# A change to a kernel

A Trainium2 kernel in raw Bass. Each change is traced through the code before it is run; then its result is given, and at the end why.

## The inputs

From the reference program:

~~~python
kernel_name = 'mk_xattn_ffn_d1_seqx_r4_6dcad5'
~~~

The reference program's inputs, by name, type and shape:

~~~text
x: float32 [4, 512, 512]
ctx_512: float32 [4, 512, 128]
L0_xattn_W0: float32 [8, 128, 64]
L0_xattn_a_self0: float32 [8, 64]
L0_xattn_a_neigh0: float32 [8, 64]
L0_xattn_b0: float32 [8, 64]
L0_xattn_W1: float32 [8, 512, 64]
L0_xattn_a_self1: float32 [8, 64]
L0_xattn_a_neigh1: float32 [8, 64]
L0_xattn_b1: float32 [8, 64]
L0_ffn_router_w: float32 [32, 512]
L0_ffn_e_bias: float32 [32]
L0_ffn_W_gate: float32 [32, 512, 256]
L0_ffn_W_up: float32 [32, 512, 256]
L0_ffn_W_down: float32 [32, 256, 512]
L0_ffn_shared_gate: float32 [512, 512]
L0_ffn_shared_up: float32 [512, 512]
L0_ffn_shared_down: float32 [512, 512]
~~~

## The kernel

This version passes the check below. Parts that the changes do not touch are left out, as marked.

~~~python
import concourse.bass as bass
from concourse import mybir
from contextlib import ExitStack
GRAPHS, SEQ, D = 4, 512, 512
P = 128
TPG = SEQ // P
TILES = GRAPHS * TPG
TOKENS = GRAPHS * SEQ
F_IN, HEADS, F_OUT = 128, 8, 64
F_HID = HEADS * F_OUT
KC = D // P
EXPERTS, GROUPS, GSIZE, TOP_GROUPS, TOP_K = 32, 8, 4, 3, 4
INNER = 256
IC = INNER // P
CAP = 80
ROW = D + EXPERTS
SCALE = 2.5
# ... lines 18 to 31 stand in the diff
LOGIT_FACTOR = 4.1
ROUNDING = 160000.0
def xattn_moe(nc, x, ctx_in, W0, a_self0, a_neigh0, b0, W1, a_self1, a_neigh1, b1,
              router_w, e_bias, W_gate, W_up, W_down, shared_gate, shared_up, shared_down, out):
    f32, u32, f32r = mybir.dt.float32, mybir.dt.uint32, mybir.dt.float32r
    ALU = mybir.AluOpType
# ... lines 38 to 40 left out
    out_rows = out.rearrange("g s d -> (g s) d")
    ctx_rows = ctx_in.rearrange("g s f -> (g s) f")
    idx_dram = [nc.dram_tensor(f"idx_dram{g}", (SEQ, 1), u32).ap() for g in range(GRAPHS)]
    rows_dram = nc.dram_tensor("rows_dram", (TOKENS, ROW), f32).ap()
    att_dram = [nc.dram_tensor(f"att_dram{g}", (SEQ + 1, D), f32).ap() for g in range(GRAPHS)]
    es = ExitStack()
    with es:
        def sb(name, shape, dt=f32):
            return es.enter_context(nc.sbuf_tensor(name, shape, dt))
        def sem(name):
            return es.enter_context(nc.semaphore(name))
        def over(name, shape, at, dt=f32):
            return nc.alloc_sbuf_tensor_at(name, shape, dt, offset=at)
# ... lines 54 to 61 left out
        at_gT = nc.sbuf_base
        gT = sb("gT", [P, 2, KC, D], f32r)
        uT = sb("uT", [P, 2, KC, D], f32r)
        at_dT = nc.sbuf_base
        dT = sb("dT", [P, 2, KC, D], f32r)
        at_ring = nc.sbuf_base
        ring = sb("ring", [P, 3, 3072])
        at_w = nc.sbuf_base
        wts = sb("wts", [P, 2, KC + 1, F_HID], f32r)
        at_hT = nc.sbuf_base
# ... lines 72 to 74 left out
        sg = sb("sg", [P, 2, SEQ])
        at_xn = nc.sbuf_base
        xn = sb("xn", [P, TPG, D])
        xn_odd = over("xn_odd", [P, TPG, D], at_ring)
        xns = [xn, xn_odd, xn, xn_odd]
        w_raw = over("w_raw", [P, KC + 1, F_HID], at_w + 4 * (KC + 1) * F_HID)
        w1_raw = over("w1_raw", [P, HEADS, KC, F_OUT], at_w + 4 * (KC + 1) * F_HID)
        w1_low_parts = over("w1_low_parts", [P, HEADS, KC, F_OUT], at_w + 4 * (KC + 1) * F_HID, f32r)
# ... lines 83 to 91 left out
        b1raw = over("b1raw", [P, F_HID], at_hT + 4 * 6 * SEQ)
# ... lines 93 to 99 left out
        h1T = [over(f"h1T{i}", [P, 2, KC, SEQ], at_ring + 4 * 2 * KC * SEQ * i, f32r) for i in range(2)]
        ctxT = [over(f"ctxT{i}", [P, 2, SEQ], at, f32r) for i, at in
                enumerate((at_ring + 4 * 4 * KC * SEQ, at_xn + 4 * 2 * D))]
        nb = over("nb", [P, 2, SEQ], at_hT)
        eb = over("eb", [P, 2, SEQ], at_hT + 4 * 2 * SEQ)
        tb = over("tb", [P, 2, SEQ], at_hT + 4 * 4 * SEQ)
        e2 = over("e2", [P, 2, SEQ], at_hT + 4 * 6 * SEQ)
        f2 = over("f2", [P, TPG, SEQ], at_th)
        absw = over("absw", [P, KC + 1, F_HID], at_dT, f32r)
# ... lines 109 to 112 left out
        normed_high_low = [over(f"normed{i}", [P, 2 * 2 * KC * SEQ], at, f32r) for i, at in enumerate((at_room, at_xs))]
# ... lines 114 to 116 left out
        ob = room[:, 0:TPG * D].rearrange("p (t d) -> p t d", t=TPG)
# ... lines 118 to 123 left out
        minus_one = sb("minus_one", [P, 1])
# ... lines 125 to 132 left out
        tok = sb("tok", [CAP, EXPERTS], u32)
        PAIR = 2 * TPG
        at = [0]
        def in_w(name, parts, *dims, dt=f32):
# ... lines 137 to 140 left out
            return over(name, [parts, *dims], at_w + at[0] - n, dt)
        rth = in_w("rth", P, GRAPHS, TPG, EXPERTS)
        S = in_w("S", P, PAIR, EXPERTS)
# ... lines 144 to 146 left out
        rgm = in_w("rgm", P, PAIR, 8)
        den = in_w("den", P, PAIR)
        sel = in_w("sel", P, TILES, EXPERTS)
        wd = in_w("wd", P, TILES, EXPERTS)
        kk1 = in_w("kk1", P, CAP)
        kk = in_w("kk", EXPERTS, CAP)
# ... lines 153 to 166 stand in the diff
        ld_sh = [sem(f"ld_sh{i}") for i in range(4)]
        ld_w0, ld_b0, ld_w1, ld_b1 = sem("ld_w0"), sem("ld_b0"), sem("ld_w1"), sem("ld_b1")
        ld_eb, ld_chk = sem("ld_eb"), sem("ld_chk")
        ld_gate_up = [sem(f"ld_gate_up{i}") for i in range(RING)]
        ld_down = [sem(f"ld_down{i}") for i in range(RING)]
        consts, ones_ready, ones_stored = sem("consts"), sem("ones_ready"), sem("ones_stored")
        top_done, idx_done, idxg_ready = sem("top_done"), sem("idx_done"), sem("idxg_ready")
        idx_stored = [sem(f"idx_stored{g}") for g in range(GRAPHS)]
        idx2_ready = [sem(f"idx2_ready{g}") for g in range(GRAPHS)]
# ... lines 176 to 182 left out
        x1_ready = [sem(f"x1_ready{g}") for g in range(GRAPHS)]
        dve = sem("dve")
        bn_done = sem("bn_done")
        ve_ready, pow_ready, ln_ready, xn_ready = sem("ve_ready"), sem("pow_ready"), sem("ln_ready"), sem("xn_ready")
        rows_x = [[sem(f"rows_x{i}{t}") for t in range(TPG)] for i in range(2)]
        rows_w = sem("rows_w")
        r_full, r_act, sel_ready, wd_ready = sem("r_full"), sem("r_act"), sem("sel_ready"), sem("wd_ready")
        x1_stored = [sem(f"x1_stored{g}") for g in range(GRAPHS)]
# ... lines 191 to 198 stand in the diff
        groups = ("T0", "T1", "W00", "W01", "T2", "T3", "CS", "W02", "RW", "BN1", "W03", "BN2", "W10", "W11", "W12",
                  "W13", "W20", "W21", "X0", "X1", "X2", "X3", "W22", "W23", "X4", "X5", "X6", "X7", "X8", "X9",
                  "X10", "X11", "L0", "L1", "X12", "X13", "X14", "X15", "L2", "L3", "SEL", "MERGE", "TOK", "EXP")
        GROUP = {step: i for i, step in enumerate(groups)}
        QUIET = 14
        split_groups = [GROUP[f"T{g}"] for g in range(GRAPHS)] + [GROUP[f"W{i}{c}"] for i in range(3) for c in range(KC)]
        split_groups += [GROUP["RW"]] + [GROUP[f"X{n}"] for n in range(TILES)]
        low_no = {n: i for i, n in enumerate(sorted(split_groups))}
# ... lines 207 to 232 stand in the diff
            return bank[6 + use_no[u] % 2]
        def out_read(u):
            kind, n = u
            if kind == "B":
# ... lines 237 to 244 stand in the diff
            return ring_at[e % RING][:, 1024:2048].rearrange("p (c i) -> p c i", c=KC)
        def ring_down(e):
            return ring_at[e % RING][:, 2048:3072].rearrange("p (c d) -> p c d", c=IC)
        arow = sb("arow", [P, 2, 2, KC])
        sums = sb("sums", [P, 2, KC])
# ... lines 250 to 300 left out
        def slow_sync(sp):
            stores = 0
            sp.wait_ge(tp_free, QUIET)
            sp.wait_ge(tp_low, sum(n < QUIET for n in low_no))
            sp.wait_ge(l1_full, TILES)
            with sp.Fori(0, TILES) as i:
                sp.dma_start(g_x, x_rows[bass.ds(i * P, P), :]).then_inc(g_load, 16)
                held(sp, g_dve, i * DVE_M + DVE_M)
                sp.dma_start(mask_dram[bass.ds(i * P, P), :], g_e).then_inc(g_store, 16)
                held(sp, g_store, i * 16 + 16)
            dve, stores, act = TILES * DVE_M, TILES * 16, 0
            for layer in range(2):
# ... lines 313 to 318 left out
                with sp.Fori(0, TILES) as i:
                    src = ctx_rows if layer == 0 else hid_dram[0]
                    sp.dma_start(g_x[:, 0:src.shape[1]], src[bass.ds(i * P, P), :]).then_inc(g_load, 16)
                    held(sp, g_act, i * ACT_F + (act + ACT_F))
                    sp.dma_start(sn_dram[:, bass.ds(i * P, P)], g_snT).then_inc(g_store, 16)
                    sp.dma_start(feat_dram[bass.ds(i * P, P), :], g_feat).then_inc(g_store, 16)
                    held(sp, g_store, i * 32 + (stores + 32))
                act, dve, stores = act + TILES * ACT_F, dve + TILES * DVE_F, stores + TILES * 32
                with sp.Fori(0, GRAPHS) as g:
                    with sp.Fori(0, TPG) as t:
                        with sp.Fori(0, HEADS) as h:
                            i = g * (TPG * HEADS) + t * HEADS + h
                            rows = g * SEQ + t * P
                            sp.dma_start(g_mask, mask_dram[bass.ds(rows, P), :]).then_inc(g_load, 16)
                            sp.dma_start(g_neigh, sn_dram[bass.ds(h + HEADS, 1), bass.ds(g * SEQ, SEQ)]
                                         .to_broadcast([P, SEQ])).then_inc(g_load, 16)
                            sp.dma_start(g_self, sn_dram[bass.ds(h, 1), bass.ds(rows, P)].rearrange("a p -> p a"),
                                         allow_slow_non_contiguous=True).then_inc(g_load, 16)
                            sp.dma_start(g_f, feat_dram[bass.ds(g * SEQ, SEQ), bass.ds(h * F_OUT, F_OUT)]
                                         .rearrange("(c p) o -> p c o", p=P)).then_inc(g_load, 16)
                            sp.dma_start(g_b, a_pair[layer][2][bass.ds(h, 1), :].to_broadcast([P, F_OUT])).then_inc(g_load, 16)
                            held(sp, g_dve, i * DVE_S + (dve + DVE_S))
                            sp.dma_start(hid_dram[layer][bass.ds(rows, P), bass.ds(h * F_OUT, F_OUT)], g_h).then_inc(g_store, 16)
# ... lines 342 to 346 left out
            sp.wait_ge(idxg_ready, GRAPHS)
            for g in range(GRAPHS):
# ... lines 349 to 353 left out
            for g in range(GRAPHS):
# ... lines 355 to 357 left out
        def slow_pool(pool):
# ... lines 359 to 361 left out
            for g in range(GRAPHS):
                pool.wait_ge(idx2_ready[g], 16 * TPG)
            pool.wait_ge(g_done, 1)
            pool.iota(ix2[:, :].rearrange("p (g t) -> p g t", g=GRAPHS), [[SEQ, GRAPHS], [1, TPG]], base=0,
                      channel_multiplier=TPG).then_inc(g_pool, 1)
            pool.wait_ge(g_pool, TILES + 1)
            for t in range(TILES):
                pool.indirect_dma_start(
                    out=xs[:, t, :], out_offset=None, in_=hid_dram[1],
                    in_offset=bass.IndirectOffsetOnAxis(ap=ix2[:, t:t + 1], axis=0),
                    compute_op=ALU.add).then_inc(g_added, 16)
# ... lines 373 to 375 left out
            for t in range(TPG * EARLY):
                pool.indirect_dma_start(
                    out=xs[:, t, :], out_offset=None, in_=att_dram[t // TPG],
                    in_offset=bass.IndirectOffsetOnAxis(ap=ix2[:, t:t + 1], axis=0),
                    compute_op=ALU.add).then_inc(g_added, 16)
            pool.wait_ge(g_added, 16 * (TILES + TPG * EARLY))
            pool.sem_inc(g_settled)
        def slow_vector(v):
# ... lines 384 to 386 left out
            with v.Fori(0, TILES) as i:
# ... lines 388 to 391 left out
                step(v.tensor_scalar(g_ve, g_mv[:, 1:2], EPS, None, ALU.add), n + 3)
# ... lines 393 to 395 left out
                step(v.tensor_scalar(g_r, g_r, -0.5, 1.5, ALU.mult, ALU.add), n + 6)
                step(v.tensor_tensor(g_r, g_r, g_r0, ALU.mult), n + 7)
                step(v.tensor_scalar(g_tmp, g_x, g_mv[:, 0:1], g_r, ALU.subtract, ALU.mult), n + 8)
                step(v.tensor_scalar(g_p, g_tmp, -1.0, 1.0, ALU.mult, ALU.add), n + 9)
                step(v.tensor_scalar(g_e, g_p, MASK, None, ALU.mult), n + 10)
            dve, loads, act, pe = TILES * DVE_M, TILES * 16, 0, 0
            for layer in range(2):
# ... lines 403 to 412 left out
                with v.Fori(0, S_ROUNDS) as i:
# ... lines 414 to 417 left out
                    step(v.tensor_tensor(g_e, g_p, g_mask, ALU.add), n + 2)
                    step(v.reduce_max(g_max, g_e, axis=AX.X), n + 3)
# ... lines 420 to 423 left out
                    step(v.scalar_tensor_tensor(g_z, bank[1][:, 0:F_OUT], g_sum, g_b, ALU.mult, ALU.add), n + 6)
                    v.wait_ge(g_act, i * ACT_S + (act + 4))
                    step(v.tensor_scalar(g_ez, g_ez, 1.0, -1.0, ALU.min, ALU.add), n + 7)
                    step(v.scalar_tensor_tensor(g_h, g_z, 0.0, g_ez, ALU.max, ALU.add), n + 8)
                dve, pe, act, loads = dve + S_ROUNDS * DVE_S, pe + S_ROUNDS * PE_S, act + S_ROUNDS * ACT_S, loads + S_ROUNDS * 80
            v.wait_ge(g_settled, 1)
        def slow_scalar(act_e):
            act, pe, dve, loads = 0, 0, TILES * DVE_M, TILES * 16
            for layer in range(2):
                kc = 1 if layer == 0 else KC
                with act_e.Fori(0, TILES) as i:
                    act_e.wait_ge(g_pe, i * PE_F + (pe + 1))
                    act_e.activation(g_xT[:, 0:kc, :], bank[0][:, 0:kc * P].rearrange("p (c n) -> p c n", c=kc), ACT.Copy).then_inc(g_act, 1)
                    act_e.wait_ge(g_pe, i * PE_F + (pe + 3))
                    act_e.activation(g_snT, bank[0][0:2 * HEADS, 0:P], ACT.Copy).then_inc(g_act, 1)
                dve, pe, act, loads = dve + TILES * DVE_F, pe + TILES * PE_F, act + TILES * ACT_F, loads + TILES * 16
                with act_e.Fori(0, S_ROUNDS) as i:
                    act_e.wait_ge(g_load, i * 80 + (loads + 80))
                    act_e.activation(g_e, g_neigh, ACT.Identity, bias=g_self).then_inc(g_act, 1)
                    act_e.wait_ge(g_dve, i * DVE_S + (dve + 4))
                    act_e.activation(g_tmp, g_e, ACT.Exp, bias=g_max, accum_out=g_sum).then_inc(g_act, 1)
                    act_e.wait_ge(g_pe, i * PE_S + (pe + 1))
                    act_e.activation(g_pT, bank[0][:, :], ACT.Copy).then_inc(g_act, 1)
# ... lines 447 to 449 left out
        def slow_tensor(pe_e):
            act, pe, dve, loads = 0, 0, TILES * DVE_M, TILES * 16
            pe_e.wait_ge(tp_free, QUIET)
            pe_e.wait_ge(tp_low, sum(n < QUIET for n in low_no))
# ... lines 454 to 488 left out
        def _(sp):
# ... lines 490 to 496 left out
            def store_x1(g):
                sp.wait_ge(x1_ready[g], 16 * TPG)
                sp.dma_start(out[g].rearrange("(p t) d -> p t d", p=P),
                             xs[:, TPG * g:TPG * g + TPG, :]).then_inc(x1_stored[g], 16)
# ... lines 501 to 505 left out
            def store_weights(g):
                sp.wait_ge(wd_ready, g // 2 + 1)
                sp.dma_start(rows_dram[SEQ * g:SEQ * g + SEQ, D:ROW].rearrange("(p t) e -> p t e", p=P),
                             wd[:, TPG * g:TPG * g + TPG, :]).then_inc(rows_w, 16)
            def load_out(g):
                if g:
                    sp.wait_ge(whole_stored[g - 1], 16)
                else:
                    sp.wait_ge(gu_full, hidden_no["S", KC - 1] + 1)
                sp.wait_ge(x1_stored[g], 16)
                sp.dma_start(ob, out[g].rearrange("(p t) d -> p t d", p=P)).then_inc(ld_out[g], 16)
            def store_whole(g):
                sp.wait_ge(d_ready, TPG * (g + 1))
                sp.dma_start(out[g].rearrange("(p t) d -> p t d", p=P), ob).then_inc(whole_stored[g], 16)
            def load_gate_up(e):
                sp.dma_start(ring_gate(e), W_gate[e].rearrange("(p c) i -> p c i", c=KC)).then_inc(ld_gate_up[e % RING], 16)
                sp.dma_start(ring_up(e), W_up[e].rearrange("(p c) i -> p c i", c=KC)).then_inc(ld_gate_up[e % RING], 16)
            def load_down(e):
                sp.dma_start(ring_down(e), W_down[e].rearrange("(c p) d -> p c d", p=P)).then_inc(ld_down[e % RING], 16)
# ... lines 525 to 532 left out
            for g in range(GRAPHS):
# ... lines 534 to 541 left out
            for i, a in enumerate((a_self0, a_neigh0, a_self1, a_neigh1)):
# ... lines 543 to 556 left out
            load_gate_up(1)
            load_down(1)
# ... lines 559 to 561 left out
            load_gate_up(2)
            load_down(2)
# ... lines 564 to 566 left out
            load_out(0)
            for n in range(3 * TPG, 4 * TPG):
                store_rows(n)
            sp.wait_ge(tp_full, GROUP["X15"] + 1)
            for t in range(TPG):
                sp.wait_ge(rows_x[1][t], 32)
            load_gate_up(0)
            load_down(0)
# ... lines 575 to 581 stand in the diff
                store_weights(g)
# ... lines 583 to 588 stand in the diff
                    load_gate_up(e)
                if e > RING:
                    sp.wait_ge(down_low, e - RING)
                    load_down(e - 1)
        @block.gpsimd
        def _(pool):
# ... lines 595 to 603 left out
            def index_twice(g):
                pool.wait_ge(idx_stored[g], 16)
                for t in range(TPG * g, TPG * g + TPG):
                    pool.indirect_dma_start(
                        out=ix2[:, t:t + 1], out_offset=None, in_=idx_dram[g],
                        in_offset=bass.IndirectOffsetOnAxis(ap=ixg[:, t:t + 1], axis=0)).then_inc(idx2_ready[g], 16)
            def add_attention(g):
                pool.wait_ge(idx2_ready[g], 16 * TPG)
                pool.wait_ge(ones_stored, 16 * GRAPHS)
# ... lines 613 to 615 left out
                for t in range(TPG * g, TPG * g + TPG):
                    pool.indirect_dma_start(
                        out=xs[:, t, :], out_offset=None, in_=att_dram[g],
                        in_offset=bass.IndirectOffsetOnAxis(ap=ix2[:, t:t + 1], axis=0),
                        compute_op=ALU.add).then_inc(x1_ready[g], 16)
# ... lines 621 to 628 left out
            def gather(e):
                if e >= XRING:
                    pool.wait_ge(*out_read(("Y", e - XRING)))
                pool.indirect_dma_start(
                    out=xg[e % XRING][:, :], out_offset=None, in_=rows_dram,
                    in_offset=bass.IndirectOffsetOnAxis(ap=tok[:, e:e + 1], axis=0)).then_inc(xg_ready[e % XRING], 16)
            def order_keys(g):
                pool.wait_ge(pow_ready, GRAPHS)
                pool.wait_ge(tp_full, GROUP["X11"] + 1)
                pool.wait_ge(rows_x[0][0], 32)
# ... lines 639 to 658 stand in the diff
            index_twice(0)
            add_attention(0)
            store_indices(1)
            store_indices(2)
            index_twice(1)
            index_twice(2)
# ... lines 665 to 674 left out
            power(3)
            for n in range(0, 4):
                order_keys(n)
            for t in range(TPG):
                pool.wait_ge(rows_x[0][t], 32)
# ... lines 680 to 694 stand in the diff
            act.wait_ge(b1_ready, 1)
            act.activation(warm[:, :], minus_one[0:1, :], ACT.Exp)
            def evac(n, dst, width=512, parts=P, shape=None, func=ACT.Copy):
                act.wait_ge(tp_full, n + 1)
                src = bank[n % 2][0:parts, 0:width]
# ... lines 700 to 706 left out
            def first_high():
                act.wait_ge(ld_w0, 16)
                act.activation(w0(HIGH), w_raw[:, KC, :], ACT.Copy).then_inc(w_high, 1)
            def second_high(c):
                act.wait_ge(ld_w1, 16)
                act.activation(w1(HIGH, c), w1_raw[:, :, c, :], ACT.Copy).then_inc(w_high, 1)
# ... lines 713 to 715 left out
            def column_sums_out():
                act.wait_ge(tp_full, GROUP["CS"] + 1)
                act.activation(sums[:, :, :], bank[GROUP["CS"] % 2][:, 0:4 * KC].rearrange("p (b n two) -> p b n two", b=2, two=2)[:, :, :, 0],
                               ACT.Copy).then_inc(tp_free, 1)
# ... lines 720 to 728 left out
            def below(n):
# ... lines 730 to 733 left out
                act.activation(nb[:, n % 2, :], bank[2 + c][:, :], ACT.Relu, bias=b0n[:, c:c + 1],
                               scale=-1.0).then_inc(n_ready, 1)
            def exponent(n):
# ... lines 737 to 739 left out
                act.activation(eb[:, n % 2, :], nb[:, n % 2, :], ACT.Exp, scale=-1.0).then_inc(e_ready, 1)
            def hidden_high(n):
# ... lines 742 to 745 left out
                act.activation(h1T[g % 2][:, HIGH, c, :], tb[:, n % 2, :], ACT.Identity,
                               bias=minus_one[:, :]).then_inc(h1_high, 1)
            def second(n):
# ... lines 749 to 751 left out
                else:
                    act.wait_ge(b1_ready, 2)
                    act.wait_ge(ones_stored, 16 * GRAPHS)
                act.activation(e2[:, n % 2, :], out_bank(("B", n))[:, :], ACT.Exp, bias=minus_one[:, :]).then_inc(e2_ready, 1)
# ... lines 756 to 760 left out
            def normed(n):
# ... lines 762 to 771 left out
                act.activation(xns[g][:, t, :], xs[:, n, :], ACT.Identity, bias=nmr[:, n:n + 1],
                               scale=rstd[:, n:n + 1]).then_inc(xn_ready, 1)
            def rows_high(n):
                g, t = divmod(n, TPG)
                if g >= 2 and t == 0:
                    act.wait_ge(xn_ready, TPG * (2 * g - 2))
                    for b in range(2 * (g - 2), 2 * (g - 1)):
                        act.wait_ge(x1_stored[b], 16)
                evac(GROUP[f"X{n}"], xT(g, HIGH)[:, :, P * t:P * t + P], shape=KC)
            def logits(g):
# ... lines 782 to 784 left out
                else:
                    act.wait_ge(f2_stored[2 + g % 2], 16 * GRAPHS)
                act.activation(sg[0:EXPERTS, g % 2, :], out_bank(("R", g))[0:EXPERTS, :], ACT.Tanh, scale=0.5).then_inc(r_act, 1)
            def logits_out(g):
                evac(GROUP[f"L{g}"], rth[:, g, :, :], TPG * EXPERTS, shape=TPG)
            def silu(u):
                kind, n = u
                i = hidden_no[u]
                cols = SEQ if kind == "S" else 2 * CAP
                act.wait_ge(gu_full, i + 1)
                if i >= 2:
                    act.wait_ge(h_ready, i - 1)
                else:
                    act.wait_ge(f2_stored[i], 16 * GRAPHS)
                act.activation(th[:, i % 2, 0:cols], bank[2 + i % 2][:, 0:cols], ACT.Silu).then_inc(gu_act, 1)
            def shared_high(u):
                i, n = hidden_no[u], u[1]
                act.wait_ge(gu_free, i + 1)
                if n % KC == 0 and n:
                    act.wait_ge(y_full, output_no["D", n - 1] + 1)
                act.activation(hT[:, HIGH, n % KC, :], th[:, i % 2, :], ACT.Copy).then_inc(s_high, 1)
# ... lines 806 to 808 left out
            def merge_out():
                act.wait_ge(rows_x[0][2], 32)
                evac(GROUP["MERGE"], key2, GRAPHS * CAP, parts=EXPERTS)
            def tokens_out():
                evac(GROUP["TOK"], tok[:, :], EXPERTS, parts=CAP)
            def spread(e):
                if e >= 3:
                    act.wait_ge(gu_full, hidden_no["E", e - 3] + 1)
                evac(GROUP["EXP"] + e, xgT[:, e % 3, :, :], KC * CAP, shape=KC)
            def split_down(e):
                act.wait_ge(ld_down[e % RING], 16 * (e // RING + 1))
                if e:
                    act.wait_ge(y_full, output_no["Y", e - 1] + 1)
# ... lines 822 to 840 stand in the diff
            below(0)
            exponent(0)
            below(1)
            second_high(0)
            exponent(1)
# ... lines 846 to 955 left out
            silu(("S", 0))
            rows_high(4)
            rows_high(5)
            shared_high(("S", 0))
            silu(("S", 1))
            rows_high(6)
            rows_high(7)
            shared_high(("S", 1))
            for n in range(8, 12):
                normed(n)
            silu(("S", 2))
# ... lines 967 to 971 left out
            shared_high(("S", 2))
            silu(("S", 3))
# ... lines 974 to 976 left out
            shared_high(("S", 3))
# ... lines 978 to 981 left out
            silu(("S", 4))
# ... lines 983 to 989 left out
            shared_high(("S", 4))
            silu(("S", 5))
            shared_high(("S", 5))
            silu(("S", 6))
            shared_high(("S", 6))
            silu(("S", 7))
            shared_high(("S", 7))
            selection_out()
            silu(("S", 8))
            silu(("S", 9))
            merge_out()
            shared_high(("S", 8))
            shared_high(("S", 9))
            silu(("S", 10))
            shared_high(("S", 10))
            silu(("S", 11))
            shared_high(("S", 11))
# ... lines 1007 to 1024 stand in the diff
            def link(ins):
                done[0] += 1
                ins.then_inc(dve, 1)
                v.wait_ge(dve, done[0])
            def low(n, part, shape=None, width=D):
# ... lines 1030 to 1055 left out
            def indices(g):
                v.wait_ge(idx_done, TPG * (g + 1))
                v.tensor_scalar(ixg[:, TPG * g:TPG * g + TPG], ix[:, TPG * g:TPG * g + TPG, 0], 0.0, None, ALU.add).then_inc(idxg_ready, 1)
            def above(n):
# ... lines 1060 to 1063 left out
                v.scalar_tensor_tensor(tb[:, n % 2, :], bank[2 + c][:, :], b0p[:, c:c + 1], eb[:, n % 2, :], ALU.add,
                                       ALU.max).then_inc(t_ready, 1)
            def hidden_low(n):
                g, c = divmod(n, KC)
                v.wait_ge(h1_high, n + 1)
                v.scalar_tensor_tensor(h1T[g % 2][:, LOW, c, :], tb[:, n % 2, :], -1.0,
                                       h1T[g % 2][:, HIGH, c, :].bitcast(f32), ALU.add, ALU.subtract).then_inc(h1_low, 1)
            def second(n):
# ... lines 1072 to 1074 left out
                v.scalar_tensor_tensor(f2[:, n % TPG, :], e2[:, n % 2, :], 1.0, out_bank(("B", n))[:, :], ALU.min,
                                       ALU.max).then_inc(f2_ready, 1)
            def prepare_bias():
                v.wait_ge(ld_b1, 32)
                v.tensor_scalar(b1row[0:1, :], b1raw[0:1, :], 1.0, None, ALU.add)
                link(v.tensor_scalar(b1raw[32:33, :], b1raw[32:33, :], 1.0, None, ALU.add))
                link(v.tensor_copy(b1row[32:33, :], b1raw[32:33, :]))
                v.tensor_tensor(b1row[32:33, :], b1raw[32:33, :], b1row[32:33, :].bitcast(f32), ALU.subtract).then_inc(b1_ready, 1)
            def largest_ctx(g):
                v.wait_ge(ld_ctx[g], 16)
                v.tensor_reduce(out=worst4[:, g:g + 1], in_=ctx_all[:, D * g:D * g + D], op=ALU.max, axis=AX.X,
                                apply_absolute_value=True).then_inc(worst4_ready, 1)
            def smallest_gap():
                v.wait_ge(sq_ready, TILES)
                link(v.tensor_scalar(msq[:, :], ssq[:, :], 1.001 / D, EPS, ALU.mult, ALU.add))
# ... lines 1090 to 1094 left out
                v.reduce_max(worst[:, 1:2], gap[:, :], axis=AX.X)
                v.wait_ge(worst4_ready, GRAPHS)
                v.reduce_max(worst[:, 0:1], worst4[:, :], axis=AX.X)
                v.tensor_reduce(out=worst[:, 2:3], in_=b0c[:, :], op=ALU.max, axis=AX.X, apply_absolute_value=True)
                v.wait_ge(tp_free, GROUP["CS"] + 1)
                v.reduce_max(worst[:, 3:4], sums[:, 0, :], axis=AX.X).then_inc(worst_ready, 1)
            def decide_weights():
# ... lines 1102 to 1104 left out
                link(v.tensor_tensor(prod[:, :, :], arow[:, :, 0, :], arow[:, :, 1, :], ALU.add))
                v.tensor_tensor(prod[:, :, :], prod[:, :, :], sums[:, :, :], ALU.mult).then_inc(prod_ready, 1)
            def decide():
                b = [bound[:, i:i + 1] for i in range(16)]
                v.wait_ge(tp_free, max(GROUP["BN1"], GROUP["BN2"]) + 1)
                v.reduce_max(bound[:, 2:4], weight_sums[:, :].rearrange("p (b n) -> p b n", b=2), axis=AX.X)
                link(v.reduce_max(bound[:, 4:8], row_maxima.rearrange("p (b n) -> p b n", b=4), axis=AX.X))
                v.tensor_tensor(b[8], b[4], b[2], ALU.mult)
                link(v.scalar_tensor_tensor(b[12], b[7], b[4], b[6], ALU.mult, ALU.add))
                link(v.scalar_tensor_tensor(b[13], b[12], 1.0, b[3], ALU.add, ALU.mult))
                link(v.tensor_tensor(b[9], b[8], b[13], ALU.max))
                link(v.tensor_scalar(b[10], b[9], LOGIT_FACTOR, ROUNDING, ALU.mult, ALU.add))
                link(v.tensor_tensor(b[14], b[10], b[10], ALU.mult))
                link(v.scalar_tensor_tensor(b[11], b[14], MASK ** -2, b[5], ALU.mult, ALU.add))
# ... lines 1119 to 1122 left out
            def variances(g):
# ... lines 1124 to 1128 left out
                v.tensor_scalar(ve[:, s], mv[:, s, 1], EPS, None, ALU.add).then_inc(ve_ready, 1)
            def scales(g):
# ... lines 1131 to 1135 left out
                link(v.tensor_scalar(nt1[:, s], nt1[:, s], -0.5, 1.5, ALU.mult, ALU.add))
# ... lines 1137 to 1139 left out
            def route_steps(pair):
# ... lines 1141 to 1148 left out
                link(v.tensor_scalar(S[:, :, :], rth[:, 2 * pair:2 * pair + 2, :, :].rearrange("p g t e -> p (g t) e"), 0.5, 0.5, ALU.mult, ALU.add))
                yield
                link(v.tensor_tensor(SB[:, :, 0:EXPERTS], S[:, :, :], ebr[:, :].unsqueeze(1).to_broadcast([P, PAIR, EXPERTS]), ALU.add))
# ... lines 1152 to 1165 left out
                link(v.tensor_tensor(GP[:, :, 0:GROUPS], top, m, ALU.add))
# ... lines 1167 to 1203 left out
            def gated(u):
                kind, n = u
                i = hidden_no[u]
                v.wait_ge(gu_act, i + 1)
                cols, up = (SEQ, bank[4 + i % 2][:, :]) if kind == "S" else (2 * CAP, bank[2 + i % 2][:, 2 * CAP:4 * CAP])
                h = th[:, i % 2, 0:cols]
                v.tensor_tensor(h, h, up, ALU.mult).then_inc(gu_free, 1)
            def split(u, high=True):
                kind, n = u
                i = hidden_no[u]
                if kind == "S":
                    cols = SEQ
                    if n % KC == 0 and n:
                        v.wait_ge(y_full, output_no["D", n - 1] + 1)
                    parts = [hT[:, h, n % KC, :] for h in (HIGH, LOW)]
                else:
                    cols = 2 * CAP
                    parts = [ehT[:, n % 2, h, :] for h in (HIGH, LOW)]
                    if n >= 2:
                        v.wait_ge(y_full, output_no["Y", n - 2] + 1)
                h = th[:, i % 2, 0:cols]
                if high:
                    v.wait_ge(gu_free, i + 1)
                    link(v.tensor_copy(parts[HIGH], h))
                else:
                    v.wait_ge(s_high, n + 1)
                v.tensor_tensor(parts[LOW], h, parts[HIGH].bitcast(f32), ALU.subtract).then_inc(h_ready, 1)
            def whole(n):
                g, t = divmod(n, TPG)
                v.wait_ge(y_full, output_no["D", n] + 1)
                v.wait_ge(ld_out[g], 16)
                v.scalar_tensor_tensor(ob[:, t, :], out_bank(("D", n))[:, :], -1.0, ob[:, t, :], ALU.add,
                                       ALU.add).then_inc(d_ready, 1)
# ... lines 1237 to 1252 left out
            def first_keys():
                v.wait_ge(tp_free, GROUP["SEL"] + 1)
                v.wait_ge(consts, 3 + GRAPHS)
# ... lines 1256 to 1272 left out
            v.tensor_scalar(b0p[:, :], b0c[:, :], 1.0, None, ALU.add).then_inc(b0_ready, 1)
# ... lines 1274 to 1395 left out
            gated(("S", 0))
# ... lines 1397 to 1399 left out
            split(("S", 0), high=False)
            gated(("S", 1))
# ... lines 1402 to 1404 left out
            split(("S", 1), high=False)
# ... lines 1406 to 1409 left out
            gated(("S", 2))
# ... lines 1411 to 1414 left out
            split(("S", 2), high=False)
            variances(3)
            scales(3)
            gated(("S", 3))
            some(routes[0], 2)
            split(("S", 3), high=False)
# ... lines 1421 to 1426 left out
            gated(("S", 4))
            some(routes[0], 1)
            whole(0)
# ... lines 1430 to 1432 left out
            whole(1)
            some(routes[0], 99)
            some(routes[1], 2)
            split(("S", 4), high=False)
            whole(2)
            some(routes[1], 1)
            some(routes[1], 3)
            whole(3)
            some(routes[1], 4)
            gated(("S", 5))
            some(routes[1], 1)
            split(("S", 5), high=False)
            some(routes[1], 2)
            gated(("S", 6))
            some(routes[1], 99)
            split(("S", 6), high=False)
            gated(("S", 7))
            split(("S", 7), high=False)
# ... lines 1451 to 1453 left out
            gated(("S", 8))
            take(key, kk1[:, :], 4)
            whole(4)
            for n in range(5, 9):
                take(key, kk1[:, :], n)
            gated(("S", 9))
            take(key, kk1[:, :], 9)
            whole(5)
            whole(6)
            for n in range(0, 3):
                take(key2, kk[:, :], n)
            whole(7)
            take(key2, kk[:, :], 3)
            split(("S", 8), high=False)
            take(key2, kk[:, :], 4)
            split(("S", 9), high=False)
            take(key2, kk[:, :], 5)
            take(key2, kk[:, :], 6)
            gated(("S", 10))
            take(key2, kk[:, :], 7)
            split(("S", 10), high=False)
# ... lines 1475 to 1477 left out
            gated(("S", 11))
            split(("S", 11), high=False)
            gated(("S", 12))
            whole(8)
            low_down(0)
            whole(9)
# ... lines 1484 to 1489 stand in the diff
                    split(u)
                elif u[0] == "Y" and u[1] + 1 < EXPERTS:
                    low_down(u[1] + 1)
        @block.tensor
        def _(pe):
# ... lines 1495 to 1509 left out
            def out_free(u):
                if use_no[u] >= 2:
                    pe.wait_ge(*out_read(out_uses[use_no[u] - 2]))
# ... lines 1513 to 1553 left out
            def second_layer(n):
# ... lines 1555 to 1562 left out
                b = out_bank(("B", n))
# ... lines 1564 to 1573 left out
            def router(g):
                pe.wait_ge(tp_low, max(low_no[GROUP[f"X{TPG * g + TPG - 1}"]], low_no[GROUP["RW"]]) + 1)
                out_free(("R", g))
                b = out_bank(("R", g))
# ... lines 1578 to 1581 left out
            def logits_out(g):
                pe.wait_ge(r_act, g + 1)
                group(GROUP[f"L{g}"], [(lambda b, t=t: b[:, EXPERTS * t:EXPERTS * t + EXPERTS],
                                        sg[0:EXPERTS, g % 2, P * t:P * t + P]) for t in range(TPG)])
            def shared_hidden(n):
                i = hidden_no["S", n]
                g, part = n // KC, n % KC
                if i >= 2:
                    pe.wait_ge(gu_free, i - 1)
                if part == 0:
                    pe.wait_ge(tp_low, low_no[GROUP[f"X{TPG * g + TPG - 1}"]] + 1)
                if n == 0:
                    pe.wait_ge(t_ready, TILES)
                    pe.wait_ge(tp_low, max(low_no[GROUP["W03"]], low_no[GROUP["W13"]]) + 1)
                for b, w in ((2, gT), (4, uT)):
                    for c in range(KC):
                        last = product(bank[b + i % 2][:, :], lambda h: w[:, h, c, P * part:P * part + P],
                                       lambda h: xT(g, h)[:, c, :], start=(c == 0), stop=(c == KC - 1))
                last.then_inc(gu_full, 1)
            def expert_hidden(e):
                i = hidden_no["E", e]
# ... lines 1603 to 1605 left out
                pe.wait_ge(ld_gate_up[e % RING], 32 * (e // RING + 1))
                for j, w in enumerate((ring_gate(e), ring_up(e))):
                    for k in range(IC):
                        at = CAP * (IC * j + k)
                        for c in range(KC):
                            last = pe.matmul(bank[2 + i % 2][:, at:at + CAP], w[:, c, P * k:P * k + P],
                                             xgT[:, e % 3, c, :], start=(c == 0), stop=(c == KC - 1))
                last.then_inc(gu_full, 1)
            def shared_out(n):
                g, t = n // TPG, n % TPG
                pe.wait_ge(h_ready, hidden_no["S", KC * g + KC - 1] + 1)
                if n == 0:
                    pe.wait_ge(tp_low, low_no[GROUP["W23"]] + 1)
                out_free(("D", n))
                b = out_bank(("D", n))
                for c in range(KC):
                    last = product(b[:, :], lambda h: hT[:, h, c, P * t:P * t + P],
                                   lambda h: dT[:, h, c, :], start=(c == 0), stop=(c == KC - 1))
                last.then_inc(y_full, 1)
            def expert_out(e):
                pe.wait_ge(h_ready, hidden_no["E", e] + 1)
                pe.wait_ge(down_low, e + 1)
                out_free(("Y", e))
                b = out_bank(("Y", e))
                for k in range(IC):
                    last = product(b[0:CAP, :], lambda h: ehT[:, e % 2, h, CAP * k:CAP * k + CAP],
                                   lambda h: down[:, h, k, :], start=(k == 0), stop=(k == IC - 1))
                last.then_inc(y_full, 1)
            def spread(e):
                pe.wait_ge(xg_ready[e % XRING], 16 * (e // XRING + 1))
                group(GROUP["EXP"] + e, [(lambda b, c=c: b[:, CAP * c:CAP * c + CAP], xg[e % XRING][:, c:D:KC])
                                         for c in range(KC)])
            def selected():
# ... lines 1639 to 1641 left out
                for g in range(GRAPHS):
# ... lines 1643 to 1647 left out
            def merged():
# ... lines 1649 to 1652 left out
                for g in range(GRAPHS):
                    last = pe.matmul(b[0:EXPERTS, CAP * g:CAP * g + CAP], ident[:, EXPERTS * g:EXPERTS * g + EXPERTS],
                                     kk1[:, :], start=True, stop=True)
                last.then_inc(tp_full, 1)
            def tokens():
                pe.wait_ge(tok_ready, 1)
                group(GROUP["TOK"], [(lambda b: b[0:CAP, 0:EXPERTS], tokf[:, :])])
# ... lines 1660 to 1712 left out
            shared_hidden(0)
            rows_in(4)
            rows_in(5)
            shared_hidden(1)
            rows_in(6)
            rows_in(7)
            shared_hidden(2)
# ... lines 1720 to 1724 left out
            shared_hidden(3)
# ... lines 1726 to 1728 left out
            shared_hidden(4)
            rows_in(12)
            rows_in(13)
            shared_out(0)
            rows_in(14)
            rows_in(15)
            shared_out(1)
            logits_out(2)
            router(3)
            shared_out(2)
            logits_out(3)
            shared_out(3)
            for n in range(5, 8):
                shared_hidden(n)
            selected()
            shared_hidden(8)
            shared_out(4)
            shared_hidden(9)
            shared_out(5)
            shared_out(6)
            merged()
            shared_out(7)
            for n in range(10, 13):
                shared_hidden(n)
# ... lines 1753 to 1760 stand in the diff
                    spread(n + 1)
                {"S": shared_hidden, "E": expert_hidden, "D": shared_out, "Y": expert_out}[kind](n)
_INS = ['x', 'ctx_512', 'L0_xattn_W0', 'L0_xattn_a_self0', 'L0_xattn_a_neigh0', 'L0_xattn_b0', 'L0_xattn_W1',
        'L0_xattn_a_self1', 'L0_xattn_a_neigh1', 'L0_xattn_b1', 'L0_ffn_router_w', 'L0_ffn_e_bias',
        'L0_ffn_W_gate', 'L0_ffn_W_up', 'L0_ffn_W_down', 'L0_ffn_shared_gate', 'L0_ffn_shared_up',
        'L0_ffn_shared_down']
_OUTS = [((GRAPHS, SEQ, D), 'float32')]
def kernel(**inputs):
# ... lines 1769 to 1774 left out
    for name in _INS:
        a = _np.ascontiguousarray(inputs[name])
        arrays[f"in_{name}_dram"] = a
        args.append(nc.dram_tensor(f"in_{name}_dram", a.shape, _mybir.dt.from_np(a.dtype), kind="ExternalInput").ap())
    for i, (shape, dtype) in enumerate(_OUTS):
        dt = _mybir.dt.from_np(_np.dtype(dtype))
        args.append(nc.dram_tensor(f"out_{i}_dram", shape, dt, kind="ExternalOutput").ap())
# ... lines 1782 to 1784 left out
~~~

## The check

Each version is built for the chip and then run in the instruction-level simulator with its race detector on. The run must end, and the outputs must be finite and agree with the reference within bounds. A version can fail by a data race, a semaphore race, a deadlock, NaN or inf, wrong values, a read of memory that it has not written, or a refusal by the build. The simulator fills memory that was never written with NaN and refuses most reads of bytes that still belong to an earlier tile.

## Change 1, to the kernel above

~~~diff
--- before.py
+++ after.py
@@ -18,14 +18,11 @@
 EPS = 1e-5
 MASK = -1e10
 SLOPE = 0.2
-RING = 5
-XRING = 6
-AHEAD = 6
+RING = 7
+XRING = 10
 WARM = 16
 EARLY, STORED = 2, 10
-WHOLE = 3
-SPREAD = 20
-EYS = 2
+EYS = 8
 ROUNDS = CAP // 8
 RETIRED = -1.0
 PAD, TAKEN = -3.0e38, -2.0e38
@@ -153,14 +150,15 @@
         kt = in_w("kt", EXPERTS, CAP)
         tokf = in_w("tokf", EXPERTS, CAP)
         down = over("down", [P, 2, IC, D], at_w, f32r)
-        xg = [over(f"xg{i}", [CAP, ROW], at_w + 4 * (2 * IC * D + ROW * i)) for i in range(XRING - 1)]
-        xg.append(over(f"xg{XRING - 1}", [CAP, ROW], at_xn + 4 * (3 * KC * CAP + 2 * 2 * 2 * CAP)))
+        xg = [over(f"xg{i}", [CAP, ROW], at_w + 4 * (2 * IC * D + ROW * i)) for i in range(5)]
+        xg.append(over("xg5", [CAP, ROW], at_xn + 4 * (3 * KC * CAP + 2 * 2 * 2 * CAP)))
+        xg += [over(f"xg{i}", [CAP, ROW], at_dT + 4 * ROW * (i - 6)) for i in range(6, XRING)]
         key = xn[:, 0, :]
         selT = xn[:, 1, :]
         key2 = xn[0:EXPERTS, 2, 0:GRAPHS * CAP]
         xgT = over("xgT", [P, 3, KC, CAP], at_xn)
         ehT = over("ehT", [P, 2, 2, 2 * CAP], at_xn + 4 * 3 * KC * CAP, f32r)
-        ey = sg[0:CAP, :, :]
+        ey = over("ey", [CAP, EYS, D], at_hT)
         bank = [es.enter_context(nc.psum_tensor(f"bank{i}", [P, 512], f32)) for i in range(8)]
         ld_x = [sem(f"ld_x{g}") for g in range(GRAPHS)]
         ld_ctx = [sem(f"ld_ctx{g}") for g in range(GRAPHS)]
@@ -191,8 +189,8 @@
         gu_free, down_high, down_low = sem("gu_free"), sem("down_high"), sem("down_low")
         gu_full, gu_act, s_high, h_ready = sem("gu_full"), sem("gu_act"), sem("s_high"), sem("h_ready")
         y_full, y_ready, d_ready = sem("y_full"), sem("y_ready"), sem("d_ready")
-        ld_out = [sem(f"ld_out{g}") for g in range(WHOLE)]
-        whole_stored = [sem(f"whole_stored{g}") for g in range(WHOLE)]
+        ld_out = [sem(f"ld_out{g}") for g in range(GRAPHS)]
+        whole_stored = [sem(f"whole_stored{g}") for g in range(GRAPHS)]
         kk1_ready, tok_ready = sem("kk1_ready"), sem("tok_ready")
         xg_ready = [sem(f"xg_ready{i}") for i in range(XRING)]
         added = sem("added")
@@ -207,26 +205,18 @@
         steps = []
         for kind, first, end in (("B", 0, 16), ("R", 0, 1), ("S", 0, 3), ("R", 1, 2), ("S", 3, 4), ("R", 2, 3),
                                  ("S", 4, 5), ("D", 0, 2), ("R", 3, 4), ("D", 2, 4), ("S", 5, 9), ("D", 4, 5),
-                                 ("S", 9, 10), ("D", 5, 8), ("S", 10, 13), ("D", 8, 12)):
+                                 ("S", 9, 10), ("D", 5, 8), ("S", 10, 13), ("D", 8, 12),
+                                 ("S", 13, 16), ("D", 12, 16)):
             steps += [(kind, n) for n in range(first, end)]
-        shared_rest = [("S", n) for n in range(13, 16)] + [("D", n) for n in range(12, 16)]
-        weight = {"S": 2, "D": 1}
-        total, spent = sum(weight[k] for k, n in shared_rest), 0
         mixed_part = []
         for e in range(EXPERTS):
             mixed_part.append(("E", e))
-            while shared_rest and spent + weight[shared_rest[0][0]] <= total * (e + 1) / SPREAD:
-                spent += weight[shared_rest[0][0]]
-                mixed_part.append(shared_rest.pop(0))
             if e:
                 mixed_part.append(("Y", e - 1))
-        mixed_part += shared_rest + [("Y", EXPERTS - 1)]
+        mixed_part.append(("Y", EXPERTS - 1))
         units = [u for u in steps if u[0] in "SD"] + mixed_part
         hidden_no = {u: i for i, u in enumerate(u for u in units if u[0] in "SE")}
         output_no = {u: i for i, u in enumerate(u for u in units if u[0] in "DY")}
-        taken_no = {u: i for i, u in enumerate(u for u in output_no if u[0] == "Y" or u[1] >= TPG * WHOLE)}
-        adds = [u for u in units if u[0] == "Y" or u[0] == "D" and u[1] >= TPG * WHOLE and u[1] % TPG == TPG - 1]
-        add_no = {u: i for i, u in enumerate(adds)}
         out_uses = [u for u in steps + mixed_part if u[0] in "BRDY"]
         use_no = {u: i for i, u in enumerate(out_uses)}
         def out_bank(u):
@@ -237,8 +227,9 @@
                 return f2_ready, n + 1
             if kind == "R":
                 return r_act, n + 1
-            return (y_ready, taken_no[u] + 1) if u in taken_no else (d_ready, n + 1)
+            return (y_ready if kind == "Y" else d_ready), n + 1
         ring_at = [ring[:, i, :] for i in range(3)] + [room[:, 2048 + 3072 * i:2048 + 3072 * (i + 1)] for i in range(2)]
+        ring_at += [over(f"ring{i}", [P, 3072], at_gT + 4 * 2 * KC * D * (i - 5)) for i in range(5, RING)]
         def ring_gate(e):
             return ring_at[e % RING][:, 0:1024].rearrange("p (c i) -> p c i", c=KC)
         def ring_up(e):
@@ -575,7 +566,7 @@
             store_whole(0)
             load_out(1)
             sp.wait_ge(gu_full, hidden_no["S", 2 * KC - 1] + 1)
-            for e in range(3, RING):
+            for e in (3, 4):
                 load_gate_up(e)
                 load_down(e)
             for g in range(GRAPHS):
@@ -583,6 +574,12 @@
             store_whole(1)
             load_out(2)
             store_whole(2)
+            load_out(3)
+            sp.wait_ge(gu_full, hidden_no["S", TILES - 1] + 1)
+            for e in range(5, RING):
+                load_gate_up(e)
+                load_down(e)
+            store_whole(3)
             for e in range(RING, EXPERTS + 1):
                 if e < EXPERTS:
                     sp.wait_ge(gu_full, hidden_no["E", e - RING] + 1)
@@ -639,20 +636,13 @@
                 pool.iota(key[EXPERTS * g:EXPERTS * g + EXPERTS, :].rearrange("e (t p) -> e t p", t=TPG),
                           [[-1, TPG], [-TPG, P]], base=TOKENS - SEQ * g, channel_multiplier=0,
                           allow_small_or_imprecise_dtypes=True).then_inc(consts, 1)
-            def add(u):
-                kind, n = u
-                pool.wait_ge(*out_read(u))
-                if add_no[u]:
-                    pool.wait_ge(added, 16 * add_no[u])
-                if kind == "D":
-                    g = n // TPG
-                    pool.wait_ge(x1_stored[g], 16)
-                    pool.dma_start(out[g].rearrange("(p t) d -> p t d", p=P), ob,
-                                   accum_op=ALU.add).then_inc(added, 16)
-                else:
-                    pool.indirect_dma_start(
-                        out=out_rows, out_offset=bass.IndirectOffsetOnAxis(ap=tok[:, n:n + 1], axis=0),
-                        in_=ey[:, n % EYS, :], in_offset=None, compute_op=ALU.add).then_inc(added, 16)
+            def add(e):
+                pool.wait_ge(*out_read(("Y", e)))
+                if e:
+                    pool.wait_ge(added, 16 * e)
+                pool.indirect_dma_start(
+                    out=out_rows, out_offset=bass.IndirectOffsetOnAxis(ap=tok[:, e:e + 1], axis=0),
+                    in_=ey[:, e % EYS, :], in_offset=None, compute_op=ALU.add).then_inc(added, 16)
             for n in range(0, 4):
                 second_low(n)
             store_indices(0)
@@ -680,15 +670,18 @@
                 pool.wait_ge(rows_x[1][t], 32)
             pool.wait_ge(rows_w, 16 * GRAPHS)
             pool.wait_ge(tp_free, GROUP["TOK"] + 1)
-            for e in range(AHEAD):
+            for e in range(6):
                 gather(e)
-            for g in range(WHOLE):
+            pool.wait_ge(y_full, output_no["D", TILES - 1] + 1)
+            for e in range(6, XRING):
+                gather(e)
+            for g in range(GRAPHS):
                 pool.wait_ge(whole_stored[g], 16)
-            for u in adds:
-                if u[0] == "Y" and u[1] + AHEAD < EXPERTS:
-                    gather(u[1] + AHEAD)
-                add(u)
-            pool.wait_ge(added, 16 * len(adds))
+            for e in range(EXPERTS):
+                add(e)
+                if e + XRING < EXPERTS:
+                    gather(e + XRING)
+            pool.wait_ge(added, 16 * EXPERTS)
         @block.scalar
         def _(act):
             act.dma_start(b0c[:, :], b0.rearrange("h o -> (h o)").rearrange("(p c) -> p c", c=KC)).then_inc(ld_b0, 16)
@@ -822,19 +815,12 @@
                 else:
                     act.wait_ge(rows_w, 16 * GRAPHS)
                 act.activation(down[:, HIGH, :, :], ring_down(e), ACT.Copy).then_inc(down_high, 1)
-            def output(u):
-                kind, n = u
-                act.wait_ge(y_full, output_no[u] + 1)
-                if kind == "D":
-                    g = n // TPG
-                    act.wait_ge(whole_stored[g - 1], 16)
-                    act.activation(ob[:, n % TPG, :], out_bank(u)[:, :], ACT.Identity,
-                                   bias=minus_one[:, :]).then_inc(y_ready, 1)
-                else:
-                    if n >= EYS:
-                        act.wait_ge(added, 16 * (add_no["Y", n - EYS] + 1))
-                    act.activation(ey[:, n % EYS, :], out_bank(u)[0:CAP, :], ACT.Copy,
-                                   scale=xg[n % XRING][:, D + n:D + n + 1]).then_inc(y_ready, 1)
+            def output(e):
+                act.wait_ge(y_full, output_no["Y", e] + 1)
+                if e >= EYS:
+                    act.wait_ge(added, 16 * (e - EYS + 1))
+                act.activation(ey[:, e % EYS, :], out_bank(("Y", e))[0:CAP, :], ACT.Copy,
+                               scale=xg[e % XRING][:, D + e:D + e + 1]).then_inc(y_ready, 1)
             first_high()
             ctx_high(0)
             ctx_high(1)
@@ -1007,18 +993,21 @@
             silu(("S", 12))
             tokens_out()
             split_down(0)
+            shared_high(("S", 12))
+            for n in range(13, 16):
+                silu(("S", n))
+                shared_high(("S", n))
             spread(0)
-            shared_high(("S", 12))
             for u in mixed_part:
-                kind, n = u
-                if kind == "Y" and n + 1 < EXPERTS:
-                    split_down(n + 1)
-                if kind in "SE":
-                    if kind == "E" and n + 1 < EXPERTS:
-                        spread(n + 1)
+                kind, e = u
+                if kind == "E":
+                    if e + 1 < EXPERTS:
+                        spread(e + 1)
                     silu(u)
                 else:
-                    output(u)
+                    if e + 1 < EXPERTS:
+                        split_down(e + 1)
+                    output(e)
         @block.vector
         def _(v):
             done = [0]
@@ -1484,6 +1473,11 @@
             whole(10)
             split(("S", 12), high=False)
             whole(11)
+            for n in range(13, 16):
+                gated(("S", n))
+                split(("S", n), high=False)
+            for n in range(12, 16):
+                whole(n)
             for u in mixed_part:
                 if u[0] in "SE":
                     gated(u)
@@ -1753,8 +1747,12 @@
             tokens()
             for n in range(8, 11):
                 shared_out(n)
+            shared_out(11)
+            for n in range(13, 16):
+                shared_hidden(n)
             spread(0)
-            shared_out(11)
+            for n in range(12, 16):
+                shared_out(n)
             for u in mixed_part:
                 kind, n = u
                 if kind == "E" and n + 1 < EXPERTS:
~~~

### Trace

1. The diff, in order.
 - Constants: RING 5→7, XRING 6→10, EYS 2→8. AHEAD, WHOLE and SPREAD go.
 - xg6..xg9 are laid over dT. ey moves from sg to at_hT as [CAP, 8, D].
 - ld_out and whole_stored grow to 4 each.
 - S13..15 and D12..15 leave mixed_part for steps. taken_no and add_no go, and out_read changes.
 - ring5 and ring6 are laid over gT and uT.
 - SP gains load_out(3), loads 5 and 6, and store_whole(3).
 - Pool: add(e) covers experts only; gathers 6..9 come after a y_full wait.
 - Act: output(e) covers Y only, with a new order around spread(0).
 - DVE and PE get explicit S13..15 and D12..15.

2. Sizes. gT, uT and dT are each 2·4·512·4 = 16384 bytes. ring5 takes 12288 from at_gT. ring6 starts at at_gT + 4·2·4·512 = +16384, which is uT, and again fits. xg6..xg9 take 4·2176 = 8704 bytes of dT. ey is 8·512·4 = 16384 bytes per partition; hT is indexed [h, c, 0:512] over 2·4·512 words, and e2 already reaches at_hT + 4·8·SEQ. No `sb` allocation grows. Ten semaphores are added (2+2+4+1+1) against the hardware's 256; the complete count stands partly in omitted lines.

3. Numbering. steps now hold S0..15 and D0..15, so hidden_no S n = n and E e = 16+e; output_no D n = n and Y e = 16+e. out_uses gives B 16, R 4, D 16, so Y0 has use 36, bank 6. PE issue order must match: D8, 9, 10, 11, S13, 14, 15, spread(0), D12..15, then E0, E1, Y0, E2. S and D counts increase in number order, so every gu_full and y_full value names the intended product.

4. Does PE's new order deadlock around S12/D11? Act runs tokens_out, split_down(0), shared_high(12), which waits for y_full 12, i.e. D11. PE now issues shared_out(11) before S13. D10 needs d_ready 9 (whole 8), D11 needs d_ready 10 (whole 9). DVE runs whole(8), low_down(0), whole(9), whole(10), split S12, whole(11). low_down(0) depends on split_down(0), which Act issues ahead of shared_high(12). Split S12 needs y_full 12 and s_high 13, and neither needs whole(11). The chain advances.

5. S13..15. PE S13 needs gu_free 12, given by gated S11. Act silu(13) needs gu_full 14 and h_ready 12. DVE gated 13 needs gu_act 14; shared_high(13) needs gu_free 14; split 13 needs s_high 14. For S14: PE gu_free 13, silu h_ready 13, which is split S12. S15: gu_free 14, h_ready 14. Act alternates silu and shared_high just as DVE alternates gated and split, with no crossed wait. PE gets ahead by at most two hidden banks.

6. spread(0). PE reaches it after S15 and waits on xg_ready[0]. Could Pool be behind D15? Gathers 0..5 stand before `pool.wait_ge(y_full, output_no["D", TILES - 1] + 1)`, and their TOK wait is met by tokens_out, earlier on Act. So spread(0) proceeds, then D12..15. Act evacuates spread(0) after shared_high(15); PE's spread(1) comes later, so the transpose banks do not tangle.

7. D12..15 and ob. D12 needs h_ready 16, which split S15 gives, and d_ready 11. D13 needs 12. D14 needs whole(12), which needs ld_out[3]. SP issues load_out(3) after store_whole(2), waits whole_stored[2] and x1_stored[3], then loads. Next SP waits for gu_full 16, already reachable without whole(12), and then store_whole(3) waits for d_ready 16. ob is never overwritten while its store reads it, since load_out(g) awaits the full 16 of the previous store. Y0 waits d_ready 15, Y1 waits 16, Y2 waits y_ready 1: banks 6 and 7 are handed from DVE to PE to Act in order.

8. hT to ey. output(0) waits y_full 17, so all D products have completed; PE matmuls finish in order by the Trainium skill's TensorE page. DVE's low writes to hT precede D through h_ready. The ey slot for e=8 is slot 0 and waits added 16, meaning add(0) is complete; e=31 waits 16·24, i.e. add(23), slot 7. Because each add waits for the full count of all earlier ones, these values cannot be made up from different DMAs in flight.

9. gT/uT to ring5/ring6. `sp.wait_ge(gu_full, hidden_no["S", TILES - 1] + 1)` covers the last reads of both. Their first writers were ordered before PE's reads. expert_hidden(5) waits ld_gate_up[5] ≥ 32·(0+1), both loads. Reload, first trip e=7: gu_full 17 means E0 read slot 0, then load_gate_up(7). Trip e=8: gu_full 18, load_gate_up(8), down_low 1, load_down(7) into slot 0. Middle e=20: E13 done, slot 6; down_low 13 frees expert 12, slot 5, for expert 19. Last e=32: down_low 25 frees expert 24, slot 3, and expert 31 goes to slot 3. E8 waits 32·2 on slot 1, filled by experts 1 and 8. Counts agree.

10. dT to xg6..9. y_full 16 means D15 has read dT. absw on dT dates from the bounds phase, before dT was filled. The gathers write before spread(6) waits xg_ready[6] ≥ 16. gather(10), slot 0, waits y_ready 1: output(0) has read its scale from xg[0], and Y0's completion implies spread(0) finished. gather(31) waits y_ready 22, slot 1, last held by expert 21. Each slot semaphore has a single load outstanding.

11. Output order. add(0) is preceded by waits on all four whole_stored, so store_whole(3) lands before any scatter-add. add(e) waits 16·e, as the skill's DMA page demands between accumulating DMAs on the same bytes. The former DMA add of ob for graph 3 is replaced by whole(12..15): product −1 plus loaded x1, the same sum. The final wait is 16·32, matching 32 increments.

12. Mixed loop. Act: E0 gives spread(1), silu; E1 spread(2), silu; Y0 split_down(1), output(0). spread(3) at E2 waits gu_full for E0, already issued on PE. PE's E2 needs gated E0, which DVE did before Y0's low_down(1). low_down(1) needs split_down(1), which awaits Y0, issued after E1. output(8) waits add(0), which needs whole_stored[3] and y_ready 1; both come earlier. silu(E0) uses th[0], waiting h_ready 15 (split S14). E0 on bank 2 follows S14; the reuse wait is in omitted lines and the index parity is unchanged.

13. Operands: Act reads one PSUM input and a [P,1] scale from SBUF; ey starts at partition 0; the DMA source is SBUF. All are legal kinds used before. Other uses of removed names could only be in omitted lines.

14. Weighing. No printed line gives a fault. The riskiest access is ey over hT, closed by `act.wait_ge(y_full, output_no["Y", e] + 1)`; next is ring5/6 over gT/uT, closed by the gu_full wait for S15. The leftover doubt is in omitted waits and the semaphore total. The forecast is a pass.

Verdict before the run: it passes the check (chance of passing: 87 in 100).

### Result

The version passed the check. It also gave the right result on a Trainium2 chip.

## Why change 1 passed

A near version deadlocked:

~~~text
DeadlockException: Deadlock detected!
simulate(): machine quiescent with 42 timeline(s) still parked — deadlock:
  core 0 I-1005: parked on SemWait { wait: SyncWait { sync_type: semaphore, id: 201, ant_name: Some("y_full"), wait_mode: sem_ge_imm, wait_value: Some(16), wait_reg: None }, receive_overhead_ns: 8 }
  core 0 I-1867: parked on SemWait { wait: SyncWait { sync_type: semaphore, id: 146, ant_name: Some("tp_full"), wait_mode: sem_ge_imm, wait_value: Some(44), wait_reg: None }, receive_overhead_ns: 8 }
[cut]
~~~

From that version to this one:

~~~diff
--- before.py
+++ after.py
@@ -994,9 +994,9 @@
             tokens_out()
             split_down(0)
-            spread(0)
             shared_high(("S", 12))
             for n in range(13, 16):
                 silu(("S", n))
                 shared_high(("S", n))
+            spread(0)
             for u in mixed_part:
                 kind, e = u
~~~

The easiest place to break is Act's order around the first expert transpose. PE issues `spread(0)` only after `shared_hidden(13)` to `shared_hidden(15)`. Product S15 waits `gu_free` 14, which is `gated(("S", 13))` on DVE, and that waits `gu_act` 14, the `silu` of S13 on Act. In this version Act runs `shared_high(("S", 12))` and the loop over S13 to S15 before `spread(0)`, so each link is served.

The near version has `spread(0)` first. Its `evac` waits `tp_full` for `GROUP["EXP"]` + 1 = 43 + 1 = 44, the wait of I-1867. Act then never reaches `silu` of S13. DVE also stops earlier, in the low split of S12, which needs `s_high` 13 from the `shared_high` behind the same wait. PE stops at S15, so neither transpose 0 nor D15 is issued. The parked `y_full` 16 of I-1005 is likely Pool's `pool.wait_ge(y_full, output_no["D", TILES - 1] + 1)`, a victim and not a link of the cycle. The PE and DVE waits are not in the printed part of the message.

The rule comes from the code: Act's program order must put, before the evacuation of the transpose on which it waits, every activation that the products PE issues ahead of that transpose need through buffer reuse.

The trace in hindsight. The forecast was right. Steps 5 and 6 decided it: they follow S13 to S15 through Act and DVE and place Act's evacuation of `spread(0)` after `shared_high(15)`. They do not spell out the cycle that the other order would make.

Step 12 is false in "the index parity is unchanged": before the change `hidden_no` of E0 was 13, after S0 to S12; it is now 16, so E0 moved from `bank[3]` to `bank[2]`.

Step 12's bank reuse wait, step 9's "Their first writers were ordered before PE's reads", step 10's dating of `absw` and step 2's semaphore total rest on left-out lines. The pass, in the simulator and on the chip, settles these for this version.

To carry over. When products are moved ahead of a transpose on PE, check that the engine evacuating that transpose first issues every activation those products need through buffer reuse.
